# A change to a kernel

A Trainium2 kernel in raw Bass. Each change is traced through the code before it is run; then its result is given, and at the end why.

## The inputs

From the reference program:

~~~python
kernel_name = 'mk_lm_tower_d2_tok_ids768_r4_53eee7'
~~~

The reference program's inputs, by name, type and shape:

~~~text
x: int32 [16, 128]
mask_BS_i1_0: int32 [16, 128]
L0_tok_tok_table: float32 [30522, 192]
L0_tok_seg_table: float32 [2, 192]
L0_tok_pos_table: float32 [128, 192]
L0_tok_gamma: float32 [192]
L0_tok_beta: float32 [192]
L0_attn_w_norm1: float32 [192]
L0_attn_W_in: float32 [384, 192]
L0_attn_W_gate: float32 [384, 192]
L0_attn_W_xproj: float32 [128, 384]
L0_attn_W_dt: float32 [384, 96]
L0_attn_b_dt: float32 [384]
L0_attn_A_log: float32 [384, 16]
L0_attn_D_skip: float32 [384]
L0_attn_W_out: float32 [192, 384]
L0_attn_w_ffn_norm: float32 [192]
L0_attn_W_up: float32 [512, 192]
L0_attn_W_gate_ffn: float32 [512, 192]
L0_attn_W_down: float32 [192, 512]
L0_ffn_W1: float32 [8, 768, 192]
L0_ffn_b1: float32 [8, 768]
L0_ffn_W2: float32 [8, 192, 768]
L0_ffn_b2: float32 [8, 192]
L0_ffn_Wr1: float32 [192, 192]
L0_ffn_br1: float32 [192]
L0_ffn_Wr2: float32 [8, 192]
L0_ffn_br2: float32 [8]
L1_attn_c_attn_w: float32 [192, 576]
L1_attn_c_attn_b: float32 [576]
L1_attn_c_proj_w: float32 [192, 192]
L1_attn_c_proj_b: float32 [192]
L1_ffn_gate_w: float32 [16, 192]
L1_ffn_w1: float32 [16, 512, 192]
L1_ffn_w2: float32 [16, 192, 512]
L1_ffn_w3: float32 [16, 512, 192]
L1_ffn_sw1: float32 [1024, 192]
L1_ffn_sw2: float32 [192, 1024]
L1_ffn_sw3: float32 [1024, 192]
~~~

## The kernel

This version passes the check below. Parts that the changes do not touch are left out, as marked.

~~~python
from contextlib import ExitStack
import concourse.bass as bass
from concourse import mybir
F32 = mybir.dt.float32
I32 = mybir.dt.int32
BF16 = mybir.dt.bfloat16
ACT = mybir.ActivationFunctionType
ALU = mybir.AluOpType
AXX = mybir.AxisListType.X
ds = bass.ds
P = 128
B = 16
D = 192
KH = 96
CT = 4
NCH = B // CT
CN = CT * P
NST = 16
DG = 3
FF0 = 4
E0, E1 = 8, 16
EF0, EF1 = 6, 4
SF = 8
# ... lines 24 to 26 left out
LN_EPS, RMS_EPS = 1e-5, 1e-6
# ... lines 28 to 31 left out
C_ID, C_TRI, C_ONE, C_CAUSAL = 0, 128, 256, 384
# ... lines 33 to 39 left out
V_N1, V_NF, V_BR1, V_BDT, V_DSK, V_BQK, V_ALOG, V_END = 0, 2, 4, 6, 9, 12, 18, 18 + DG * NST
def tower(nc, tok, seg, tok_tab, seg_tab, pos_tab, consts, rows, cols, w_in, w_gate, w_xdt, w_xbc, w_dt, w_out,
          w_up, w_gf, w_down, w_r1, w_r2, w_qk, w_v, w_proj, w_g, w_s1, w_s3, w_s2, e0_in, e0_out, e1_in, e1_out,
          out):
    with ExitStack() as ctx:
        def sb(name, shape, dt=F32):
            return ctx.enter_context(nc.sbuf_tensor(name, shape, dt))
        def sem(name):
            return ctx.enter_context(nc.semaphore(name))
        ps = ctx.enter_context(nc.psum_tensor("ps", [P, 8, 512], F32))
        sorted_rows = [nc.dram_tensor(f"sorted{n}", (nb * P, D), F32, kind="Internal").ap() for n, nb in ((0, NB0), (1, NB1))]
        expert_rows = [nc.dram_tensor(f"expert{n}", (nb * P, D), F32, kind="Internal").ap() for n, nb in ((0, NB0), (1, NB1))]
        h_rows = sb("h_rows", [P, B, D])
        x_rows = sb("x_rows", [P, B, D])
        tok_i = sb("tok_i", [P, B], I32)
        seg_i = sb("seg_i", [P, B], I32)
        cst = sb("cst", [P, C_END])
        row = sb("row", [P, R_END])
# ... lines 58 to 89 stand in the diff
        vh = sb("vh", [P, CT])
# ... lines 91 to 111 stand in the diff
        vr = part(9216, CT * H * (HD + 1)).rearrange("p (t h d) -> p t h d", t=CT, h=H)
        sm = [part(n, H * P).rearrange("p (b a k) -> p b a k", b=4, a=3) for n in (10240, 13824)]
        pT = [part(n, H * P).rearrange("p (h q) -> p h q", h=H) for n in (11776, 15360)]
        rden = part(13312, H)
        smax = part(13328, H)
# ... lines 117 to 125 left out
        sc0 = sc1[:, :, 0:E0]
# ... lines 127 to 130 left out
        ident = cst[:, C_ID:C_ID + P]
        gamma_b = row[:, R_GAM:R_GAM + D].rearrange("p (a d) -> p a d", a=1).broadcast_to((P, CT, D))
        beta_b = row[:, R_BET:R_BET + D].rearrange("p (a d) -> p a d", a=1).broadcast_to((P, CT, D))
        pos_b = pos[:, :].rearrange("p (a d) -> p a d", a=1).broadcast_to((P, CT, D))
        bproj_b = row[:, R_BP:R_BP + D].rearrange("p (a d) -> p a d", a=1).broadcast_to((P, CT, D))
# ... lines 136 to 141 stand in the diff
        s_bb, s_cb, s_bfree, s_cfree = sem("s_bb"), sem("s_cb"), sem("s_bfree"), sem("s_cfree")
        s_decfree, s_cbfree = sem("s_decfree"), sem("s_cbfree")
        s_dec, s_scan, s_cs, s_hc, s_sumd = sem("s_dec"), sem("s_scan"), sem("s_cs"), sem("s_hc"), sem("s_sumd")
        s_y, s_yT, s_op = sem("s_y"), sem("s_yT"), sem("s_op")
        s_hf, s_hfT, s_fT = sem("s_hf"), sem("s_hfT"), sem("s_fT")
        s_gu, s_sl, s_act, s_dn = sem("s_gu"), sem("s_sl"), sem("s_act"), sem("s_dn")
        s_xn, s_xnT, s_rT, s_r1, s_hr, s_sc, s_ch = [sem(n) for n in ("s_xn", "s_xnT", "s_rT", "s_r1", "s_hr", "s_sc", "s_ch")]
        s_mask, s_rank, s_dl, s_ex, s_pos = [[sem(f"{n}{m}") for m in range(2)] for n in ("s_mask", "s_rank", "s_dl", "s_ex", "s_pos")]
        s_scat = [sem(f"s_scat{m}") for m in range(2)]
        s_w1 = [[sem(f"s_w1_{m}{k}") for k in range(2)] for m in range(2)]
        s_w2 = [[sem(f"s_w2_{m}{k}") for k in range(2)] for m in range(2)]
        s_xb = [[sem(f"s_xb_{m}{k}") for k in range(2)] for m in range(2)]
        s_w1f = [[sem(f"s_w1f_{m}{k}") for k in range(2)] for m in range(2)]
        s_w2f = [[sem(f"s_w2f_{m}{k}") for k in range(2)] for m in range(2)]
        s_xbf = [[sem(f"s_xbf_{m}{k}") for k in range(2)] for m in range(2)]
        s_bt, s_bx, s_bh, s_ba, s_by, s_yb, s_bg = [[sem(f"{n}{m}") for m in range(2)] for n in ("s_bt", "s_bx", "s_bh", "s_ba", "s_by", "s_yb", "s_bg")]
        s_ybf = [[sem(f"s_ybf_{m}{k}") for k in range(2)] for m in range(2)]
        s_yo = [[sem(f"s_yo_{m}{k}") for k in range(2)] for m in range(2)]
        s_g = [sem(f"s_g{m}") for m in range(2)]
        t_xn, t_xnT, t_xT, t_qk, t_qkT, t_v, t_vr = [sem(n) for n in ("t_xn", "t_xnT", "t_xT", "t_qk", "t_qkT", "t_v", "t_vr")]
        t_s, t_ms, t_sm, t_p, t_pt, t_pT, t_o, t_or = [sem(n) for n in ("t_s", "t_ms", "t_sm", "t_p", "t_pt", "t_pT", "t_o", "t_or")]
        t_oT, t_oTs, t_pr, t_fn, t_fnT, t_fT = [sem(n) for n in ("t_oT", "t_oTs", "t_pr", "t_fn", "t_fnT", "t_fT")]
        t_rs, t_gu, t_sl, t_act, t_dn, t_ch = [sem(n) for n in ("t_rs", "t_gu", "t_sl", "t_act", "t_dn", "t_ch")]
        s_fin, s_out = sem("s_fin"), sem("s_out")
        ctx.enter_context(nc.allow_non_contiguous_dma("small vectors"))
        block = ctx.enter_context(nc.Block())
        @block.sync
        def _(sp):
# ... lines 170 to 184 stand in the diff
                sp.dma_start(dst, zero.rearrange("p (a c) -> p a c", a=1).broadcast_to((P, nb // 4, 768)))\
                  .then_inc(s_zero, 16)
            def expert_loads(m, nb, t_in, t_out, n_in, n_out):
                sp.wait_ge(s_pos[m], 1)
                sp.wait_ge(s_scat[m], 32 * 16)
                with sp.Fori(0, nb // 2) as i:
                    for k in range(2):
                        sp.wait_ge(s_xbf[m][k], i + 1)
                        sp.nop(nofuse=True)
                        sp.dma_start(xb[k], sorted_rows[m][ds((i * 2 + k) * P, P), :]).then_inc(s_xb[m][k], 16)
                    e = [sp.value_load(eid[0:1, ds(i * 2 + k, 1)], min_val=0, max_val=t_in.shape[0] - 1) for k in range(2)]
                    for k in range(2):
                        sp.wait_ge(s_w1f[m][k], i + 1)
                        sp.nop(nofuse=True)
                        sp.dma_start(ew_in[k][:, 0:n_in], t_in[ds(e[k], 1), :, :].rearrange("a p n -> (a p) n"))\
                          .then_inc(s_w1[m][k], 16)
                    for k in range(2):
                        sp.wait_ge(s_w2f[m][k], i + 1)
# ... lines 203 to 208 stand in the diff
                sp.wait_ge(s_fin, c + 1)
                sp.dma_start(out[c * CT:(c + 1) * CT].rearrange("t p d -> p t d"), h_rows[:, c * CT:(c + 1) * CT, :])\
                  .then_inc(s_out, 16)
            sp.wait_ge(s_out, NCH * 16)
# ... lines 213 to 236 stand in the diff
                for t in range(B):
                    for r in range(2):
                        pool.indirect_dma_start(sorted_rows[m], bass.IndirectOffsetOnAxis(pos_i[:, r, t:t + 1], 0),
                                                x_rows[:, t, :], None).then_inc(s_scat[m], 16)
            def store_blocks(m, nb):
                with pool.Fori(0, nb // 2) as i:
                    for k in range(2):
                        pool.wait_ge(s_yb[m], i * 2 + k + 1)
                        pool.nop(nofuse=True)
                        pool.dma_start(expert_rows[m][ds((i * 2 + k) * P, P), :], yb[k]).then_inc(s_yo[m][k], 16)
# ... lines 247 to 258 left out
            for m, nb in ((0, NB0), (1, NB1)):
                scatter(m)
                store_blocks(m, nb)
# ... lines 262 to 310 stand in the diff
                if m:
                    act.activation(rt(7, B * ne), rt(6, B * ne), ACT.Exp)
                act.drain().then_inc(s_ex[m], 1)
            route_exp(0, E0)
            with act.Fori(0, NB0 // 2) as i:
                for k in range(2):
                    act.wait_ge(s_w2[0][k], i * 16 + 16)
                    act.wait_ge(s_bh[0], i * 2 + k + 1)
                    for f in range(EF0):
                        act.activation(hbT[k][:, f, :], ps[:, 1 + 2 * k + f // 4, (f % 4) * P:(f % 4 + 1) * P], ACT.Relu,
                                       bias=ew_out[k][:, EF0 * D + f:EF0 * D + f + 1])
                    act.drain().then_inc(s_ba[0], 1)
            with act.Fori(0, NCH) as i:
# ... lines 324 to 337 left out
                for f in range(SF):
                    act.wait_ge(t_gu, i * SF + f + 1)
                    act.activation(actT1[:, f, :], ps[:, 2 * (f % 3), :], ACT.Silu).then_inc(t_sl, 1)
# ... lines 341 to 347 left out
        def _(pe):
            def transposes(src, bank):
                for k in range(2):
                    for j in range(CT):
                        last = pe.transpose(ps[0:KH, bank + k, j * P:(j + 1) * P], src[:, j, k * KH:(k + 1) * KH], ident)
                return last
            def accumulate(o, pairs):
                for n, (lhs, rhs) in enumerate(pairs):
                    last = pe.matmul(o, lhs, rhs, start=(n == 0), stop=(n == len(pairs) - 1))
# ... lines 357 to 434 stand in the diff
                pe.matmul(ps[:, 1, 0:B * ne], cst[:, C_ONE:C_ONE + P], rt(2, B * ne), start=True, stop=True).then_inc(s_rank[m], 1)
            def expert_blocks(m, nb, fg, gated):
                for k in range(2):
                    pe.sem_inc(s_xbf[m][k], 1)
                    pe.sem_inc(s_w1f[m][k], 1)
                    pe.sem_inc(s_w2f[m][k], 1)
# ... lines 441 to 447 left out
                def pair(i, more):
                    for k in range(2):
                        pe.wait_ge(s_bx[m], i * 2 + k + 1)
                        pe.wait_ge(s_w1[m][k], i * 16 + 16)
                        for half in range(2 if gated else 1):
                            for f in range(fg):
                                bank = 1 + 2 * k + (half if gated else f // 4)
# ... lines 455 to 524 left out
            def shared_chunk(i):
                pe.wait_ge(t_fn, i + 1)
                transposes(nr, 6).then_inc(t_fnT, 1)
# ... lines 528 to 531 left out
                for f in range(SF):
                    m = slice(f * P, (f + 1) * P)
                    if f >= 3:
                        pe.wait_ge(t_act, i * SF + f - 2)
                    accumulate(ps[:, 2 * (f % 3), :], [(ws1[:, k, m], xT[:, k, :]) for k in range(2)])
                    accumulate(ps[:, 2 * (f % 3) + 1, :], [(ws3[:, k, m], xT[:, k, :]) for k in range(2)]).then_inc(t_gu, 1)
                pe.wait_ge(t_act, i * SF + SF)
# ... lines 539 to 544 stand in the diff
            route_counts(1, E1)
            expert_blocks(1, NB1, EF1, True)
        @block.vector
        def _(ve):
            def rstd(eps, rms):
# ... lines 550 to 568 left out
            def norm(dst, src, eps, rms=False):
                for j in range(CT):
                    ve.bn_stats(st[:, j, :], src[:, j, :])
                ve.drain()
                for j in range(CT):
                    ve.bn_aggr(mv[:, j, :], st[:, j, :])
                ve.drain()
                rstd(eps, rms)
                for j in range(CT):
                    if rms:
                        ve.tensor_scalar(dst[:, j, :], src[:, j, :], yy[:, j:j + 1], None, ALU.mult)
                    else:
                        ve.tensor_scalar(dst[:, j, :], src[:, j, :], mv[:, j, 0:1], yy[:, j:j + 1], ALU.subtract, ALU.mult)
            def rows_of(bank):
                return ps[:, bank:bank + 2, 0:2 * D].rearrange("p b (j d) -> p b j d", j=2)
            def quad(t):
                return t[:, :, :].rearrange("p (b j) d -> p b j d", b=2)
# ... lines 586 to 681 stand in the diff
                def et(n):
                    return rt(n, B * ne).rearrange("p (e t) -> p e t", e=ne)
                def per_tile(ap):
                    return ap.rearrange("p (t a) -> p t a", a=1).broadcast_to((P, B, ne))
# ... lines 686 to 884 left out
def kernel(**inputs):
# ... lines 886 to 928 left out
    named = dict(
        tok=a["x"].T, seg=a["mask_BS_i1_0"].T, tok_tab=a["L0_tok_tok_table"], seg_tab=a["L0_tok_seg_table"],
        pos_tab=a["L0_tok_pos_table"], consts=c, rows=rows, cols=cols,
        w_in=halves(a["L0_attn_W_in"].T), w_gate=halves(a["L0_attn_W_gate"].T),
        w_xdt=groups(wx[:KH].T), w_xbc=groups(np.concatenate([wx[KH:].T] * 3, 1)), w_dt=a["L0_attn_W_dt"].T,
        w_out=groups(a["L0_attn_W_out"].T), w_up=halves(a["L0_attn_W_up"].T), w_gf=halves(a["L0_attn_W_gate_ffn"].T),
        w_down=groups(a["L0_attn_W_down"].T), w_r1=halves(a["L0_ffn_Wr1"].T), w_r2=halves(a["L0_ffn_Wr2"].T),
        w_qk=halves(np.concatenate([strips(wa[:, :D]), strips(wa[:, D:2 * D])], 1)), w_v=halves(wa[:, 2 * D:]),
        w_proj=halves(a["L1_attn_c_proj_w"]), w_g=halves(a["L1_ffn_gate_w"].T),
        w_s1=halves(a["L1_ffn_sw1"].T), w_s3=halves(a["L1_ffn_sw3"].T), w_s2=groups(a["L1_ffn_sw2"].T),
# ... lines 939 to 946 left out
~~~

## The check

Each version is built for the chip and then run in the instruction-level simulator with its race detector on. The run must end, and the outputs must be finite and agree with the reference within bounds. A version can fail by a data race, a semaphore race, a deadlock, NaN or inf, wrong values, a read of memory that it has not written, or a refusal by the build. The simulator fills memory that was never written with NaN and refuses most reads of bytes that still belong to an earlier tile.

## Change 1, to the kernel above

~~~diff
--- before.py
+++ after.py
@@ -58,32 +58,33 @@
         col = sb("col", [P, V_END])
         pos = sb("pos", [P, D])
         sel = sb("sel", [KH, 32], BF16)
-        neg_a = sb("neg_a", [P, DG, NST])
-        diag_d = sb("diag_d", [P, DG, P])
-        win = sb("win", [KH, 2, DG * P])
-        wgate = sb("wgate", [KH, 2, DG * P])
-        wxdt = sb("wxdt", [P, DG, KH])
-        wxbc = sb("wxbc", [P, DG, KH])
-        wdt = sb("wdt", [KH, DG * P])
-        wout = sb("wout", [P, DG, D])
-        wup = sb("wup", [KH, 2, FF0 * P])
-        wgf = sb("wgf", [KH, 2, FF0 * P])
-        wdown = sb("wdown", [P, FF0, D])
-        wr1 = sb("wr1", [KH, 2, D])
+        wreg = sb("wreg", [P, 7936])
+        def carve(shapes):
+            out, at = [], 0
+            for parts, *dims in shapes:
+                n = 1
+                for d in dims:
+                    n *= d
+                ap = wreg[0:parts, at:at + n]
+                out.append(ap.rearrange("p (a b) -> p a b", a=dims[0]) if len(dims) == 2 else ap)
+                at += n
+            return out
+        win, wgate, wxdt, wxbc, wdt, wout, wup, wgf, wdown, wr1, diag_d, neg_a = carve([
+            (KH, 2, DG * P), (KH, 2, DG * P), (P, DG, KH), (P, DG, KH), (KH, DG * P), (P, DG, D), (KH, 2, FF0 * P),
+            (KH, 2, FF0 * P), (P, FF0, D), (KH, 2, D), (P, DG, P), (P, DG, NST)])
+        wqk, wv, wproj, ws1, ws3, ws2 = carve([
+            (KH, 2, 6 * P), (KH, 2, D), (KH, 2, D), (KH, 2, SF * P), (KH, 2, SF * P), (P, SF, D)])
         wr2 = sb("wr2", [KH, 2, E0])
-        wqk = sb("wqk", [KH, 2, 6 * P])
-        wv = sb("wv", [KH, 2, D])
-        wproj = sb("wproj", [KH, 2, D])
         wg = sb("wg", [KH, 2, E1])
-        ws1 = sb("ws1", [KH, 2, SF * P])
-        ws3 = sb("ws3", [KH, 2, SF * P])
-        ws2 = sb("ws2", [P, SF, D])
         ew_in = [sb(f"ew_in{k}", [KH, 2048]) for k in range(2)]
         ew_out = [sb(f"ew_out{k}", [P, EF0 * D + EF0 + D]) for k in range(2)]
         er = sb("er", [P, CT, D])
         mr = sb("mr", [P, CT, D])
         nr = sb("nr", [P, CT, D])
         xT = sb("xT", [KH, 2, CN])
+        erF = sb("erF", [P, CT, D])
+        nrF = sb("nrF", [P, CT, D])
+        xTF = sb("xTF", [KH, 2, CN])
         st = sb("st", [P, CT, 6])
         mv = sb("mv", [P, CT, 2])
         vv = sb("vv", [P, CT])
@@ -91,21 +92,21 @@
         yy = sb("yy", [P, CT])
         tt = sb("tt", [P, CT])
         ti = sb("ti", [P, CT], I32)
-        arena = sb("arena", [P, 12 * 1536])
+        arena = sb("arena", [P, 13 * 1536 + FF0 * CN])
         def part(n, words, parts=P):
             return arena[0:parts, n:n + words]
         def wide(n):
             return part(n * 1536, 1536).rearrange("p (g t) -> p g t", g=DG)
         zT, dtT, uT, tA = wide(0), wide(1), wide(2), wide(3)
-        dec, bxs, hid, hc = [wide(4), wide(5)], [wide(6), wide(7)], [wide(8), wide(9)], [wide(10), wide(11)]
-        tB = wide(8)
-        actT0 = part(8 * 1536, FF0 * CN).rearrange("p (f t) -> p f t", f=FF0)
-        hrT = part(10 * 1536, 2 * CN, KH).rearrange("p (f t) -> p f t", f=2)
+        dec, bxs, hid, hc = [wide(4), wide(5)], wide(6), [wide(7), wide(8)], [wide(9), wide(10)]
+        dtN, yT = wide(11), wide(12)
+        actT0 = part(13 * 1536, FF0 * CN).rearrange("p (f t) -> p f t", f=FF0)
         cs = sb("cs", [P, 2, CN])
-        dti = cs[0:KH, 0, :]
-        bc_r = cs[0:KH, 1, :]
+        dti = xTF[:, 0, :]
+        bc_r = xTF[:, 1, :]
+        bc_b = nrF[0:KH, 0:2, :].rearrange("p j d -> p (j d)").bitcast(BF16)[:, 0:CN]
         bc_p = sb("bc_p", [KH, CN], BF16)
-        bc_b = nr[0:KH, 0:2, :].rearrange("p j d -> p (j d)").bitcast(BF16)[:, 0:CN]
+        bc_n = sb("bc_n", [KH, CN], BF16)
         g1 = part(0, B * D).rearrange("p (t d) -> p t d", t=B)
         g2 = part(B * D, B * D).rearrange("p (t d) -> p t d", t=B)
         qkT = part(6144, 6 * CN).rearrange("p (f t) -> p f t", f=6)
@@ -136,6 +137,7 @@
         s_idx, s_wa, s_wb, s_zero, s_zz = sem("s_idx"), sem("s_wa"), sem("s_wb"), sem("s_zero"), sem("s_zz")
         s_emb = sem("s_emb")
         s_cst, s_neg = sem("s_cst"), sem("s_neg")
+        s_fsum, s_fn, s_femb = sem("s_fsum"), sem("s_fn"), sem("s_femb")
         s_hn, s_hnT, s_xT = sem("s_hn"), sem("s_hnT"), sem("s_xT")
         s_z, s_gate, s_sig, s_zs = sem("s_z"), sem("s_gate"), sem("s_sig"), sem("s_zs")
         s_xd, s_xbc, s_dti, s_bcp, s_dt, s_sp, s_u = [sem(n) for n in ("s_xd", "s_xbc", "s_dti", "s_bcp", "s_dt", "s_sp", "s_u")]
@@ -170,15 +172,13 @@
             sp.dma_start(tok_i[:, :], tok).then_inc(s_idx, 16)
             sp.dma_start(seg_i[:, :], seg).then_inc(s_idx, 16)
             first = [(cst[:, :], consts), (row[:, :], rows.broadcast_to((P, R_END))), (col[:, :], cols), (pos[:, :], pos_tab),
-                     (win[:, :, :], w_in), (wgate[:, :, :], w_gate), (wxdt[:, :, :], w_xdt), (wxbc[:, :, :], w_xbc),
-                     (wdt[:, :], w_dt), (wout[:, :, :], w_out), (wup[:, :, :], w_up), (wgf[:, :, :], w_gf),
-                     (wdown[:, :, :], w_down), (wr1[:, :, :], w_r1), (wr2[:, :, :], w_r2)]
-            later = [(wqk[:, :, :], w_qk), (wv[:, :, :], w_v), (wproj[:, :, :], w_proj), (wg[:, :, :], w_g),
-                     (ws1[:, :, :], w_s1), (ws3[:, :, :], w_s3), (ws2[:, :, :], w_s2)]
+                     (win, w_in), (wgate, w_gate), (wxdt, w_xdt), (wxbc, w_xbc),
+                     (wdt, w_dt), (wout, w_out), (wup, w_up), (wgf, w_gf),
+                     (wdown, w_down), (wr1, w_r1), (wr2[:, :, :], w_r2), (wg[:, :, :], w_g)]
+            later = [(wqk, w_qk), (wv, w_v), (wproj, w_proj),
+                     (ws1, w_s1), (ws3, w_s3), (ws2, w_s2)]
             for dst, src in first:
                 sp.dma_start(dst, src).then_inc(s_wa, 16)
-            for dst, src in later:
-                sp.dma_start(dst, src).then_inc(s_wb, 16)
             sp.wait_ge(s_zz, 1)
             for m, nb in ((0, NB0), (1, NB1)):
                 dst = sorted_rows[m].rearrange("(p n c) d -> p n (c d)", p=P, c=4)
@@ -203,6 +203,9 @@
                         sp.nop(nofuse=True)
                         sp.dma_start(ew_out[k][:, 0:n_out], t_out[ds(e[k], 1), :, :].rearrange("a p n -> (a p) n"))\
                           .then_inc(s_w2[m][k], 16)
+            sp.wait_ge(s_ch, NCH)
+            for dst, src in later:
+                sp.dma_start(dst, src).then_inc(s_wb, 16)
             expert_loads(0, NB0, e0_in, e0_out, 2 * EF0 * P, EF0 * D + EF0 + D)
             expert_loads(1, NB1, e1_in, e1_out, 4 * EF1 * P, EF1 * D)
             for c in range(NCH):
@@ -213,24 +216,48 @@
         @block.gpsimd
         def _(pool):
             pool.wait_ge(s_idx, 32)
-            for c in range(NCH):
+            def embed(c):
                 for t in range(c * CT, (c + 1) * CT):
                     pool.indirect_dma_start(h_rows[:, t, :], None, tok_tab, bass.IndirectOffsetOnAxis(tok_i[:, t:t + 1], 0))\
                         .then_inc(s_emb, 16)
                     pool.indirect_dma_start(x_rows[:, t, :], None, seg_tab, bass.IndirectOffsetOnAxis(seg_i[:, t:t + 1], 0))\
                         .then_inc(s_emb, 16)
                 pool.wait_ge(s_emb, (c + 1) * 2 * CT * 16)
+            def enter_sum(c):
+                pool.tensor_tensor(erF[:, :, :], h_rows[:, ds(c * CT, CT), :], x_rows[:, ds(c * CT, CT), :], ALU.add)
+                pool.drain()
+                pool.tensor_tensor(erF[:, :, :], erF[:, :, :], pos_b, ALU.add)
+                pool.drain().then_inc(s_fsum, 1)
+            def enter_affine(c):
+                pool.wait_ge(s_fn, c + 1)
+                pool.tensor_tensor(erF[:, :, :], erF[:, :, :], gamma_b, ALU.mult)
+                pool.drain()
+                pool.tensor_tensor(erF[:, :, :], erF[:, :, :], beta_b, ALU.add)
+                pool.drain().then_inc(s_femb, 1)
+            def scan_chunk(i, last):
+                for s in range(NST):
+                    k, n = s % 2, i * NST + s
+                    pool.wait_ge(s_scan, n + 1)
+                    pool.wait_ge(s_cs, n + 1)
+                    pool.wait_ge(s_sumd, n + 1)
+                    pool.tensor_tensor(hc[k], hid[k], cs[:, k:k + 1, :].broadcast_to((P, DG, CN)), ALU.mult)\
+                        .then_inc(s_hc, 1)
+                    pool.drain().then_inc(s_cfree, 1)
+                    if not last and s == 0:
+                        enter_sum(i + 1)
+                    if not last and s == 4:
+                        enter_affine(i + 1)
+            embed(0)
+            pool.wait_ge(s_wa, 16 * 16)
+            enter_sum(0)
+            embed(1)
+            enter_affine(0)
+            for c in range(2, NCH):
+                embed(c)
             pool.sem_inc(s_cfree, 2)
-            with pool.Fori(0, NCH) as i:
-                with pool.Fori(0, NST // 2) as q:
-                    for k in range(2):
-                        n = i * NST + q * 2 + k
-                        pool.wait_ge(s_scan, n + 1)
-                        pool.wait_ge(s_cs, n + 1)
-                        pool.wait_ge(s_sumd, n + 1)
-                        pool.tensor_tensor(hc[k], hid[k], cs[:, k:k + 1, :].broadcast_to((P, DG, CN)), ALU.mult)\
-                            .then_inc(s_hc, 1)
-                        pool.drain().then_inc(s_cfree, 1)
+            with pool.Fori(0, NCH - 1) as i:
+                scan_chunk(i, False)
+            scan_chunk(NCH - 1, True)
             def scatter(m):
                 pool.wait_ge(s_zero, 32)
                 pool.wait_ge(s_pos[m], 1)
@@ -262,49 +289,73 @@
                 gather(m, nb)
         @block.scalar
         def _(act):
-            act.wait_ge(s_wa, 15 * 16)
-            act.activation(neg_a[:, :, :], col[:, V_ALOG:V_END].rearrange("p (g s) -> p g s", g=DG), ACT.Exp).then_inc(s_neg, 1)
-            act.sem_inc(s_cbfree, 2)
-            with act.Fori(0, NCH) as i:
+            act.wait_ge(s_wa, 16 * 16)
+            act.activation(neg_a, col[:, V_ALOG:V_END].rearrange("p (g s) -> p g s", g=DG), ACT.Exp).then_inc(s_neg, 1)
+            def enter_gates(c, gs):
+                for g in gs:
+                    act.wait_ge(s_gate, c * DG + g + 1)
+                    act.activation(tA[:, g, :], ps[:, (5, 7, 6)[g], :], ACT.Sigmoid).then_inc(s_sig, 1)
+            def enter_low(c):
+                act.wait_ge(s_xd, c + 1)
+                act.activation(dti, ps[0:KH, 5, :], ACT.Copy).then_inc(s_dti, 1)
+            def enter_softplus(c):
                 for g in range(DG):
-                    act.wait_ge(s_gate, i * DG + g + 1)
-                    act.activation(tA[:, g, :], ps[:, 5 + g, :], ACT.Sigmoid).then_inc(s_sig, 1)
-                act.wait_ge(s_xd, i + 1)
-                act.activation(dti, ps[0:KH, 0, :], ACT.Copy).then_inc(s_dti, 1)
-                for g in range(DG):
-                    act.wait_ge(s_dt, i * DG + g + 1)
+                    act.wait_ge(s_dt, c * DG + g + 1)
                     bdt = col[:, V_BDT + g:V_BDT + g + 1]
                     act.activation(tA[:, g, :], ps[:, 5 + g, :], ACT.Abs, bias=bdt)
-                    act.activation(dtT[:, g, :], ps[:, 5 + g, :], ACT.Relu, bias=bdt)
+                    act.activation(dtN[:, g, :], ps[:, 5 + g, :], ACT.Relu, bias=bdt)
                 act.drain()
-                act.activation(tB, tA, ACT.Exp, scale=-1.0)
+                act.activation(tA, tA, ACT.Exp, scale=-1.0)
                 act.drain()
-                act.activation(tA, tB, ACT.Ln, bias=1.0)
+                act.activation(tA, tA, ACT.Ln, bias=1.0)
                 act.drain().then_inc(s_sp, 1)
+            def leave_silu(c, fs):
+                for f in fs:
+                    act.wait_ge(s_gu, c * FF0 + f + 1)
+                    act.activation(actT0[:, f, :], ps[:, (5, 7, 6, 5)[f], :], ACT.Silu).then_inc(s_sl, 1)
+            def leave_router(c):
+                act.wait_ge(s_r1, c + 1)
+                for k in range(2):
+                    act.activation(xT[:, k, :], ps[0:KH, 5 + k, :], ACT.Relu, bias=col[0:KH, V_BR1 + k:V_BR1 + k + 1])
+                act.drain().then_inc(s_hr, 1)
+            def scan_chunk(i, first, last):
                 act.wait_ge(s_u, i + 1)
-                with act.Fori(0, NST // 2) as q:
-                    for k in range(2):
-                        n = i * NST + q * 2 + k
-                        act.wait_ge(s_decfree, n + 1)
-                        for g in range(DG):
-                            o = dec[k][:, g, :].rearrange("p (b t) -> p b t", b=CT)
-                            s = dtT[:, g, :].rearrange("p (b t) -> p b t", b=CT)
-                            act.activation(o[:, :, 1:P], s[:, :, 1:P], ACT.Exp,
-                                           scale=neg_a[:, g, ds(q * 2 + k, 1)])
-                        act.drain().then_inc(s_dec, 1)
-                        act.wait_ge(s_cb, n + 1)
-                        act.wait_ge(s_cfree, n + 1)
-                        act.activation(cs[:, k, :], ps[:, 5 + k, :], ACT.Copy).then_inc(s_cs, 1)
-                        act.drain().then_inc(s_cbfree, 1)
+                for s in range(NST):
+                    k, n = s % 2, i * NST + s
+                    act.wait_ge(s_decfree, n + 1)
+                    for g in range(DG):
+                        o = dec[k][:, g, :].rearrange("p (b t) -> p b t", b=CT)
+                        t = dtT[:, g, :].rearrange("p (b t) -> p b t", b=CT)
+                        act.activation(o[:, :, 1:P], t[:, :, 1:P], ACT.Exp, scale=neg_a[:, g, s:s + 1])
+                    act.drain().then_inc(s_dec, 1)
+                    act.wait_ge(s_cb, n + 1)
+                    act.wait_ge(s_cfree, n + 1)
+                    act.activation(cs[:, k, :], ps[:, 1, :], ACT.Copy).then_inc(s_cs, 1)
+                    act.drain().then_inc(s_cbfree, 1)
+                    if not first:
+                        if s in (4, 5):
+                            leave_silu(i - 1, ((0, 1), (2, 3))[s - 4])
+                        if s == 9:
+                            leave_router(i - 1)
+                    if not last:
+                        if s in (11, 12):
+                            enter_gates(i + 1, ((0, 1), (2,))[s - 11])
+                        if s == 13:
+                            enter_low(i + 1)
+                        if s == 15:
+                            enter_softplus(i + 1)
                 act.wait_ge(s_y, i + 1)
-                act.activation(uT, ps[:, 2:5, :], ACT.Copy).then_inc(s_yT, 1)
-                for f in range(FF0):
-                    act.wait_ge(s_gu, i * FF0 + f + 1)
-                    act.activation(actT0[:, f, :], ps[:, 4 + f, :], ACT.Silu).then_inc(s_sl, 1)
-                act.wait_ge(s_r1, i + 1)
-                for k in range(2):
-                    act.activation(hrT[:, k, :], ps[0:KH, k, :], ACT.Relu, bias=col[0:KH, V_BR1 + k:V_BR1 + k + 1])
-                act.drain().then_inc(s_hr, 1)
+                act.activation(yT, ps[:, 2:5, :], ACT.Copy).then_inc(s_yT, 1)
+            act.sem_inc(s_cbfree, 1)
+            enter_gates(0, (0, 1, 2))
+            enter_low(0)
+            enter_softplus(0)
+            scan_chunk(0, True, False)
+            with act.Fori(1, NCH - 1) as i:
+                scan_chunk(i, False, False)
+            scan_chunk(NCH - 1, False, True)
+            leave_silu(NCH - 1, range(FF0))
+            leave_router(NCH - 1)
             def route_exp(m, ne):
                 act.wait_ge(s_dl[m], 1)
                 act.activation(rt(5, B), rt(4, B), ACT.Exp)
@@ -357,78 +408,139 @@
                 return last
             def row_slot(bank, j):
                 return ps[:, bank + j // 2, (j % 2) * D:(j % 2 + 1) * D]
-            pe.wait_ge(s_wa, 15 * 16)
+            pe.wait_ge(s_wa, 16 * 16)
             pe.wait_ge(s_cst, 1)
-            pe.sem_inc(s_sumd, 2)
-            with pe.Fori(0, NCH) as i:
-                pe.wait_ge(s_hn, i + 1)
-                transposes(nr, 0).then_inc(s_hnT, 1)
-                pe.wait_ge(s_xT, i + 1)
-                for g in range(DG):
-                    m = slice(g * P, (g + 1) * P)
-                    accumulate(ps[:, 5 + g, :], [(wgate[:, k, m], xT[:, k, :]) for k in range(2)]).then_inc(s_gate, 1)
-                for g in range(DG):
-                    m = slice(g * P, (g + 1) * P)
-                    last = accumulate(ps[:, 2 + g, :], [(win[:, k, m], xT[:, k, :]) for k in range(2)])
-                last.then_inc(s_z, 1)
-                pe.wait_ge(s_zs, i + 1)
-                accumulate(ps[0:KH, 0, :], [(wxdt[:, g, :], zT[:, g, :]) for g in range(DG)]).then_inc(s_xd, 1)
-                accumulate(ps[0:KH, 1, :], [(wxbc[:, g, :], zT[:, g, :]) for g in range(DG)]).then_inc(s_xbc, 1)
-                pe.wait_ge(s_dti, i + 1)
+            def enter_turn(c):
+                pe.wait_ge(s_hn, c + 1)
+                transposes(nrF, 5).then_inc(s_hnT, 1)
+            def enter_in(c, g):
+                m = slice(g * P, (g + 1) * P)
+                if g == 0:
+                    pe.wait_ge(s_xT, c + 1)
+                if g == 2:
+                    pe.wait_ge(s_zs, c * DG + 1)
+                accumulate(ps[:, (5, 7, 6)[g], :], [(wgate[:, k, m], xTF[:, k, :]) for k in range(2)]).then_inc(s_gate, 1)
+                if g:
+                    pe.wait_ge(s_sig, c * DG + g)
+                accumulate(ps[:, (6, 5, 7)[g], :], [(win[:, k, m], xTF[:, k, :]) for k in range(2)]).then_inc(s_z, 1)
+            def enter_low(c):
+                pe.wait_ge(s_zs, c * DG + DG)
+                accumulate(ps[0:KH, 5, :], [(wxdt[:, g, :], zT[:, g, :]) for g in range(DG)]).then_inc(s_xd, 1)
+                accumulate(ps[0:KH, 6, :], [(wxbc[:, g, :], zT[:, g, :]) for g in range(DG)]).then_inc(s_xbc, 1)
+            def enter_steps(c):
+                pe.wait_ge(s_dti, c + 1)
+                pe.wait_ge(s_bcp, c + 1)
                 for g in range(DG):
                     pe.matmul(ps[:, 5 + g, :], wdt[:, g * P:(g + 1) * P], dti, start=True, stop=True).then_inc(s_dt, 1)
-                def spread(q, k):
-                    n = i * NST + q * 2 + k
+            def leave_out(c):
+                pe.wait_ge(s_yT, c + 1)
+                for j in range(CT):
+                    last = accumulate(row_slot(5, j), [(yT[:, g, j * P:(j + 1) * P], wout[:, g, :]) for g in range(DG)])
+                last.then_inc(s_op, 1)
+            def leave_turn(c):
+                pe.wait_ge(s_hf, c + 1)
+                transposes(nr, 5).then_inc(s_hfT, 1)
+            def leave_mlp(c, f):
+                m = slice(f * P, (f + 1) * P)
+                if f == 0:
+                    pe.wait_ge(s_fT, c + 1)
+                if f >= 2:
+                    pe.wait_ge(s_act, c * FF0 + f - 1)
+                accumulate(ps[:, (5, 7, 6, 5)[f], :], [(wgf[:, k, m], xT[:, k, :]) for k in range(2)])
+                if f:
+                    pe.wait_ge(s_sl, c * FF0 + f)
+                accumulate(ps[:, (6, 5, 7, 6)[f], :], [(wup[:, k, m], xT[:, k, :]) for k in range(2)]).then_inc(s_gu, 1)
+            def leave_down(c):
+                pe.wait_ge(s_act, c * FF0 + FF0)
+                for j in range(CT):
+                    o = ps[:, (7, 5)[j // 2], (j % 2) * D:(j % 2 + 1) * D]
+                    last = accumulate(o, [(actT0[:, f, j * P:(j + 1) * P], wdown[:, f, :]) for f in range(FF0)])
+                last.then_inc(s_dn, 1)
+            def leave_turn_again(c):
+                pe.wait_ge(s_xn, c + 1)
+                transposes(nr, 6).then_inc(s_xnT, 1)
+            def leave_router(c):
+                pe.wait_ge(s_rT, c + 1)
+                for f in range(2):
+                    last = accumulate(ps[0:KH, 5 + f, :], [(wr1[:, k, f * KH:(f + 1) * KH], xT[:, k, :]) for k in range(2)])
+                last.then_inc(s_r1, 1)
+            def leave_scores(c):
+                pe.wait_ge(s_hr, c + 1)
+                for j in range(CT):
+                    last = accumulate(ps[:, 7, j * E0:(j + 1) * E0], [(xT[:, k, j * P:(j + 1) * P], wr2[:, k, :]) for k in range(2)])
+                last.then_inc(s_sc, 1)
+            def scan_chunk(i, first, last):
+                def spread(s):
+                    n = i * NST + s
                     pe.wait_ge(s_bfree, n + 1)
                     pe.nop(nofuse=True)
-                    pe.matmul(ps[:, k, :], sel[:, ds(q * 2 + k, 1)].broadcast_to((KH, P)), bc_p[:, :],
-                              start=True, stop=True).then_inc(s_bb, 1)
+                    pe.matmul(ps[:, 0, :], sel[:, s:s + 1].broadcast_to((KH, P)), bc_p[:, :], start=True, stop=True).then_inc(s_bb, 1)
                     pe.wait_ge(s_cbfree, n + 1)
                     pe.nop(nofuse=True)
-                    pe.matmul(ps[:, 5 + k, :], sel[:, ds(q * 2 + k + NST, 1)].broadcast_to((KH, P)), bc_p[:, :],
+                    pe.matmul(ps[:, 1, :], sel[:, NST + s:NST + s + 1].broadcast_to((KH, P)), bc_p[:, :],
                               start=True, stop=True).then_inc(s_cb, 1)
-                def add_state(q, k, stop=False):
-                    pe.wait_ge(s_hc, i * NST + q * 2 + k + 1)
-                    for g in range(DG):
-                        last = pe.matmul(ps[:, 2 + g, :], ident, hc[k][:, g, :], start=False, stop=stop)
-                    last.then_inc(s_sumd, 1)
                 pe.wait_ge(s_u, i + 1)
+                if not first:
+                    pe.wait_ge(s_yT, i)
+                spread(0)
                 for g in range(DG):
                     pe.matmul(ps[:, 2 + g, :], diag_d[:, g, :], zT[:, g, :], start=True, stop=False)
-                spread(0, 0)
-                spread(0, 1)
-                with pe.Fori(0, NST // 2 - 1) as q:
-                    for k in range(2):
-                        spread(q + 1, k)
-                        add_state(q, k)
-                add_state(NST // 2 - 1, 0)
-                add_state(NST // 2 - 1, 1, stop=True)
+                for s in range(NST):
+                    if s + 1 < NST:
+                        spread(s + 1)
+                    if not first:
+                        if s == 0:
+                            leave_out(i - 1)
+                        if s == 3:
+                            leave_turn(i - 1)
+                        if s in (4, 5):
+                            leave_mlp(i - 1, 2 * s - 8)
+                            leave_mlp(i - 1, 2 * s - 7)
+                        if s == 6:
+                            leave_down(i - 1)
+                        if s == 8:
+                            leave_turn_again(i - 1)
+                        if s == 9:
+                            leave_router(i - 1)
+                        if s == 10:
+                            leave_scores(i - 1)
+                    if not last:
+                        if s == 10:
+                            enter_turn(i + 1)
+                        if s == 11:
+                            if not first:
+                                pe.wait_ge(s_ch, i)
+                            enter_in(i + 1, 0)
+                            enter_in(i + 1, 1)
+                        if s == 12:
+                            enter_in(i + 1, 2)
+                        if s == 13:
+                            enter_low(i + 1)
+                        if s == 15:
+                            enter_steps(i + 1)
+                    pe.wait_ge(s_hc, i * NST + s + 1)
+                    for g in range(DG):
+                        add = pe.matmul(ps[:, 2 + g, :], ident, hc[s % 2][:, g, :], start=False, stop=(s == NST - 1))
+                    add.then_inc(s_sumd, 1)
                 pe.drain().then_inc(s_y, 1)
-                pe.wait_ge(s_yT, i + 1)
-                for j in range(CT):
-                    last = accumulate(row_slot(0, j), [(uT[:, g, j * P:(j + 1) * P], wout[:, g, :]) for g in range(DG)])
-                last.then_inc(s_op, 1)
-                pe.wait_ge(s_hf, i + 1)
-                transposes(nr, 2).then_inc(s_hfT, 1)
-                pe.wait_ge(s_fT, i + 1)
-                for f in range(FF0):
-                    m = slice(f * P, (f + 1) * P)
-                    accumulate(ps[:, 4 + f, :], [(wgf[:, k, m], xT[:, k, :]) for k in range(2)])
-                    accumulate(ps[:, f, :], [(wup[:, k, m], xT[:, k, :]) for k in range(2)]).then_inc(s_gu, 1)
-                pe.wait_ge(s_act, i * FF0 + FF0)
-                for j in range(CT):
-                    last = accumulate(row_slot(4, j), [(actT0[:, f, j * P:(j + 1) * P], wdown[:, f, :]) for f in range(FF0)])
-                last.then_inc(s_dn, 1)
-                pe.wait_ge(s_xn, i + 1)
-                transposes(nr, 6).then_inc(s_xnT, 1)
-                pe.wait_ge(s_rT, i + 1)
-                for f in range(2):
-                    last = accumulate(ps[0:KH, f, :], [(wr1[:, k, f * KH:(f + 1) * KH], xT[:, k, :]) for k in range(2)])
-                last.then_inc(s_r1, 1)
-                pe.wait_ge(s_hr, i + 1)
-                for j in range(CT):
-                    last = accumulate(ps[:, 2, j * E0:(j + 1) * E0], [(hrT[:, k, j * P:(j + 1) * P], wr2[:, k, :]) for k in range(2)])
-                last.then_inc(s_sc, 1)
+            pe.sem_inc(s_sumd, 2)
+            enter_turn(0)
+            for g in range(DG):
+                enter_in(0, g)
+            enter_low(0)
+            enter_steps(0)
+            scan_chunk(0, True, False)
+            with pe.Fori(1, NCH - 1) as i:
+                scan_chunk(i, False, False)
+            scan_chunk(NCH - 1, False, True)
+            leave_out(NCH - 1)
+            leave_turn(NCH - 1)
+            for f in range(FF0):
+                leave_mlp(NCH - 1, f)
+            leave_down(NCH - 1)
+            leave_turn_again(NCH - 1)
+            leave_router(NCH - 1)
+            leave_scores(NCH - 1)
             def route_counts(m, ne):
                 pe.wait_ge(s_mask[m], 1)
                 pe.matmul(ps[:, 0, 0:B * ne], cst[:, C_TRI:C_TRI + P], rt(2, B * ne), start=True, stop=True)
@@ -539,6 +651,7 @@
                 for j in range(CT):
                     last = accumulate(row_slot(6, j), [(actT1[:, f, j * P:(j + 1) * P], ws2[:, f, :]) for f in range(SF)])
                 last.then_inc(t_dn, 1)
+            pe.wait_ge(s_wb, 6 * 16)
             with pe.Fori(0, NCH) as i:
                 attention_chunk(i)
                 shared_chunk(i)
@@ -586,96 +699,151 @@
             ve.memset(zero, 0.0).then_inc(s_zz, 1)
             for k in range(2):
                 ve.memset(dec[k].rearrange("p g (b t) -> p (g b) t", b=CT)[:, :, 0:1], 0.0)
-            ve.wait_ge(s_wa, 15 * 16)
+            ve.wait_ge(s_wa, 16 * 16)
             ve.tensor_copy(sel[:, :], cst[0:KH, C_SEL:C_SEL + 32])
             for g in range(DG):
                 ve.tensor_scalar(diag_d[:, g, :], ident, col[:, V_DSK + g:V_DSK + g + 1], None, ALU.mult)
             ve.wait_ge(s_neg, 1)
-            ve.tensor_scalar(neg_a[:, :, :], neg_a[:, :, :], -1.0, None, ALU.mult)
+            ve.tensor_scalar(neg_a, neg_a, -1.0, None, ALU.mult)
             ve.drain().then_inc(s_cst, 1)
             ve.wait_ge(s_zero, 32)
-            ve.sem_inc(s_bfree, 2)
+            ve.sem_inc(s_bfree, 1)
             ve.sem_inc(s_decfree, 2)
-            with ve.Fori(0, NCH) as i:
-                chunk = ds(i * CT, CT)
-                ve.wait_ge(s_emb, i * (2 * CT * 16) + 2 * CT * 16)
-                ve.tensor_tensor(er[:, :, :], h_rows[:, chunk, :], x_rows[:, chunk, :], ALU.add)
-                ve.drain()
-                ve.tensor_tensor(er[:, :, :], er[:, :, :], pos_b, ALU.add)
-                ve.drain()
-                norm(er, er, LN_EPS)
-                ve.drain()
-                ve.tensor_tensor(er[:, :, :], er[:, :, :], gamma_b, ALU.mult)
-                ve.drain()
-                ve.tensor_tensor(er[:, :, :], er[:, :, :], beta_b, ALU.add)
-                ve.drain()
-                norm(mr, er, LN_EPS)
-                ve.drain()
-                norm(nr, mr, RMS_EPS, rms=True)
+            def enter_norm(c):
+                ve.wait_ge(s_fsum, c + 1)
+                norm(erF, erF, LN_EPS)
+                ve.drain().then_inc(s_fn, 1)
+            def enter_rows(c):
+                ve.wait_ge(s_femb, c + 1)
+                ve.tensor_copy(h_rows[:, ds(c * CT, CT), :], erF[:, :, :])
+                norm(nrF, erF, LN_EPS)
+                ve.drain()
+                ve.tensor_copy(x_rows[:, ds(c * CT, CT), :], nrF[:, :, :])
+            def enter_rms(c):
+                ve.drain()
+                norm(nrF, nrF, RMS_EPS, rms=True)
                 ve.drain().then_inc(s_hn, 1)
-                ve.wait_ge(s_hnT, i + 1)
+            def enter_xT(c):
+                ve.wait_ge(s_hnT, c + 1)
                 for k in range(2):
-                    ve.tensor_scalar(xT[:, k, :], ps[0:KH, k, :], col[0:KH, V_N1 + k:V_N1 + k + 1], None, ALU.mult)
+                    ve.tensor_scalar(xTF[:, k, :], ps[0:KH, 5 + k, :], col[0:KH, V_N1 + k:V_N1 + k + 1], None, ALU.mult)
                 ve.drain().then_inc(s_xT, 1)
-                ve.wait_ge(s_z, i + 1)
-                ve.wait_ge(s_sig, i * DG + DG)
-                ve.tensor_tensor(zT, ps[:, 2:5, :], tA, ALU.mult)
-                ve.drain().then_inc(s_zs, 1)
-                ve.wait_ge(s_xbc, i + 1)
-                ve.wait_ge(s_dti, i + 1)
-                ve.tensor_copy(bc_p[:, :], ps[0:KH, 1, :])
-                ve.drain()
-                ve.tensor_tensor(bc_r, ps[0:KH, 1, :], bc_p[:, :], ALU.subtract)
-                ve.drain()
+            def enter_z(c):
+                for g in range(DG):
+                    ve.wait_ge(s_z, c * DG + g + 1)
+                    ve.wait_ge(s_sig, c * DG + g + 1)
+                    ve.tensor_tensor(zT[:, g, :], ps[:, (6, 5, 7)[g], :], tA[:, g, :], ALU.mult).then_inc(s_zs, 1)
+            def enter_bc(c):
+                ve.wait_ge(s_xbc, c + 1)
+                ve.wait_ge(s_dti, c + 1)
+                ve.tensor_copy(bc_n[:, :], ps[0:KH, 6, :])
+                ve.drain()
+                ve.tensor_tensor(bc_r, ps[0:KH, 6, :], bc_n[:, :], ALU.subtract)
+                ve.drain().then_inc(s_bcp, 1)
                 ve.tensor_copy(bc_b, bc_r)
-                ve.tensor_copy(bc_p[32:64, :], bc_r[32:64, :])
+                ve.tensor_copy(bc_n[32:64, :], bc_r[32:64, :])
                 ve.drain()
                 ve.tensor_tensor(bc_r, bc_r, bc_b, ALU.subtract)
                 ve.drain()
-                ve.tensor_copy(bc_p[64:96, :], bc_r[64:96, :])
-                ve.wait_ge(s_sp, i + 1)
-                ve.tensor_tensor(dtT, dtT, tA, ALU.add)
+                ve.tensor_copy(bc_n[64:96, :], bc_r[64:96, :])
+                ve.drain()
+            def hand_over(c):
+                ve.wait_ge(s_sp, c + 1)
+                ve.tensor_copy(bc_p[:, :], bc_n[:, :])
+                ve.tensor_tensor(dtT, dtN, tA, ALU.add)
                 ve.drain()
                 ve.tensor_tensor(uT, dtT, zT, ALU.mult)
                 ve.drain().then_inc(s_u, 1)
-                with ve.Fori(0, NST // 2) as q:
-                    for k in range(2):
-                        n = i * NST + q * 2 + k
-                        ve.wait_ge(s_bb, n + 1)
-                        ve.tensor_tensor(bxs[k], uT, ps[:, k:k + 1, :].broadcast_to((P, DG, CN)), ALU.mult)
-                        ve.drain().then_inc(s_bfree, 1)
-                        ve.wait_ge(s_dec, n + 1)
-                        ve.wait_ge(s_cfree, n + 1)
-                        ve.tensor_tensor_scan(hid[k].rearrange("p g t -> p (g t)"), dec[k].rearrange("p g t -> p (g t)"),
-                                              bxs[k].rearrange("p g t -> p (g t)"), 0.0, ALU.mult, ALU.add).then_inc(s_scan, 1)
-                        ve.drain().then_inc(s_decfree, 1)
-                ve.wait_ge(s_op, i + 1)
-                ve.tensor_tensor(quad(mr), quad(mr), rows_of(0), ALU.add)
-                ve.drain()
-                ve.tensor_tensor(er[:, :, :], er[:, :, :], mr[:, :, :], ALU.add)
+            def leave_rows(c):
+                ve.wait_ge(s_op, c + 1)
+                chunk = ds(c * CT, CT)
+                ve.tensor_tensor(quad(mr), x_rows[:, chunk, :].rearrange("p (b j) d -> p b j d", b=2), rows_of(5), ALU.add)
+                ve.drain()
+                ve.tensor_tensor(er[:, :, :], h_rows[:, chunk, :], mr[:, :, :], ALU.add)
                 norm(nr, mr, RMS_EPS, rms=True)
                 ve.drain().then_inc(s_hf, 1)
-                ve.wait_ge(s_hfT, i + 1)
+            def leave_xT(c):
+                ve.wait_ge(s_hfT, c + 1)
                 for k in range(2):
-                    ve.tensor_scalar(xT[:, k, :], ps[0:KH, 2 + k, :], col[0:KH, V_NF + k:V_NF + k + 1], None, ALU.mult)
+                    ve.tensor_scalar(xT[:, k, :], ps[0:KH, 5 + k, :], col[0:KH, V_NF + k:V_NF + k + 1], None, ALU.mult)
                 ve.drain().then_inc(s_fT, 1)
-                for f in range(FF0):
-                    ve.wait_ge(s_sl, i * FF0 + f + 1)
-                    ve.tensor_tensor(actT0[:, f, :], actT0[:, f, :], ps[:, f, :], ALU.mult).then_inc(s_act, 1)
-                ve.wait_ge(s_dn, i + 1)
-                ve.tensor_tensor(quad(er), quad(er), rows_of(4), ALU.add)
-                ve.drain()
-                ve.tensor_copy(h_rows[:, chunk, :], er[:, :, :])
+            def leave_act(c, fs):
+                for f in fs:
+                    ve.wait_ge(s_sl, c * FF0 + f + 1)
+                    ve.tensor_tensor(actT0[:, f, :], actT0[:, f, :], ps[:, (6, 5, 7, 6)[f], :], ALU.mult).then_inc(s_act, 1)
+            def leave_norm(c):
+                ve.wait_ge(s_dn, c + 1)
+                for b, bank in ((0, 7), (1, 5)):
+                    ve.tensor_tensor(er[:, 2 * b:2 * b + 2, :], er[:, 2 * b:2 * b + 2, :],
+                                     ps[:, bank, 0:2 * D].rearrange("p (j d) -> p j d", j=2), ALU.add)
+                ve.drain()
+                ve.tensor_copy(h_rows[:, ds(c * CT, CT), :], er[:, :, :])
                 norm(nr, er, LN_EPS)
                 ve.drain().then_inc(s_xn, 1)
-                ve.tensor_copy(x_rows[:, chunk, :], nr[:, :, :])
-                ve.wait_ge(s_xnT, i + 1)
+                ve.tensor_copy(x_rows[:, ds(c * CT, CT), :], nr[:, :, :])
+            def leave_rT(c):
+                ve.wait_ge(s_xnT, c + 1)
                 ve.tensor_copy(xT[:, :, :], ps[0:KH, 6:8, :])
                 ve.drain().then_inc(s_rT, 1)
-                ve.wait_ge(s_sc, i + 1)
-                ve.tensor_tensor(sc0[:, chunk, :], ps[:, 2, 0:CT * E0].rearrange("p (j e) -> p j e", e=E0),
+            def leave_scores(c):
+                ve.wait_ge(s_sc, c + 1)
+                ve.tensor_tensor(sc0[:, ds(c * CT, CT), :], ps[:, 7, 0:CT * E0].rearrange("p (j e) -> p j e", e=E0),
                                  row[:, R_BR2:R_BR2 + E0].rearrange("p (a e) -> p a e", a=1).broadcast_to((P, CT, E0)), ALU.add)
                 ve.drain().then_inc(s_ch, 1)
+            def scan_chunk(i, first, last):
+                hand_over(i)
+                for s in range(NST):
+                    k, n = s % 2, i * NST + s
+                    ve.wait_ge(s_bb, n + 1)
+                    ve.tensor_tensor(bxs, uT, ps[:, 0:1, :].broadcast_to((P, DG, CN)), ALU.mult)
+                    ve.drain().then_inc(s_bfree, 1)
+                    ve.wait_ge(s_dec, n + 1)
+                    ve.wait_ge(s_cfree, n + 1)
+                    ve.tensor_tensor_scan(hid[k].rearrange("p g t -> p (g t)"), dec[k].rearrange("p g t -> p (g t)"),
+                                          bxs.rearrange("p g t -> p (g t)"), 0.0, ALU.mult, ALU.add).then_inc(s_scan, 1)
+                    ve.drain().then_inc(s_decfree, 1)
+                    if not first:
+                        if s == 1:
+                            leave_rows(i - 1)
+                        if s == 3:
+                            leave_xT(i - 1)
+                        if s in (4, 5):
+                            leave_act(i - 1, ((0, 1), (2, 3))[s - 4])
+                        if s == 6:
+                            leave_norm(i - 1)
+                        if s == 8:
+                            leave_rT(i - 1)
+                        if s == 10:
+                            leave_scores(i - 1)
+                    if not last:
+                        if s == 2:
+                            enter_norm(i + 1)
+                        if s == 7:
+                            enter_rows(i + 1)
+                        if s == 9:
+                            enter_rms(i + 1)
+                        if s == 10:
+                            enter_xT(i + 1)
+                        if s == 12:
+                            enter_z(i + 1)
+                        if s == 14:
+                            enter_bc(i + 1)
+            enter_norm(0)
+            enter_rows(0)
+            enter_rms(0)
+            enter_xT(0)
+            enter_z(0)
+            enter_bc(0)
+            scan_chunk(0, True, False)
+            with ve.Fori(1, NCH - 1) as i:
+                scan_chunk(i, False, False)
+            scan_chunk(NCH - 1, False, True)
+            leave_rows(NCH - 1)
+            leave_xT(NCH - 1)
+            leave_act(NCH - 1, range(FF0))
+            leave_norm(NCH - 1)
+            leave_rT(NCH - 1)
+            leave_scores(NCH - 1)
             def route(m, ne, nb, sc):
                 def te(n):
                     return rt(n, B * ne).rearrange("p (t e) -> p t e", t=B)
~~~

### Trace

1. Hunks in order.
 - Weights: one `wreg` [P, 7936] carved twice; new `erF`, `nrF`, `xTF`.
 - Arena becomes 13*1536+2048 words. `bxs` is single; `hid`, `hc` move; `dtN`, `yT` are new; `dti`, `bc_r` alias `xTF`, and `bc_b` aliases `nrF`; `bc_n` is new.
 - Semaphores `s_fsum`, `s_fn`, `s_femb` are added.
 - SP: `first` has 16 entries, `later` has 6 and waits on `s_ch`.
 - Pool: embedding sums and affine join the scan.
 - ACT, PE, DVE: chunk i's scan is interleaved with leave(i-1) and enter(i+1). Banks 0 and 1 hold B and C, banks 2-4 the sum, banks 5-7 the side work.
 - PE waits for `s_wb` 96 before attention.

2. Carving. The first set is 768+768+288+288+384+576+1024+1024+768+384+384+48 = 6704 words. The second is 1536+384+384+2048+2048+1536 = 7936, exactly `wreg`. Separate weights took 14640 words, so 6704 are saved. Added are 2560 (the F buffers), 3584 (arena) and 256 (`bc_n`), 6400 in all. SBUF use shrinks.

3. Can the second set overwrite live weights? SP waits `s_ch` >= 4, raised by DVE after `s_sc`. PE read `wr1` before `s_r1`, which leads through ACT's `s_hr` to `s_sc`. Matmuls complete in program order, so earlier weights are finished too. ACT's last `neg_a` read precedes its `s_dec` increment, which DVE awaited. `wr2` and `wg` lie outside.

4. Load counts. `first` is 4+4+4+4 = 16, and Pool, ACT, PE and DVE wait for 256. `later` gives 96, and PE waits 96. Any older wait on `s_wb` would stand in lines left out (455 to 524 or elsewhere). The old total was 112, so an unchanged wait for 112 could not be met; no printed line shows one. This stays an open risk.

5. Prologue. Pool loads chunk 0, waits `s_emb` 128, sums into `erF`, and raises `s_fsum`=1. DVE normalises and raises `s_fn`=1. Pool loads chunk 1, applies the affine, and raises `s_femb`=1. DVE copies to `h_rows`, norms into `nrF`, copies to `x_rows`, and after a drain does RMS in place. Each embed waits out its own DMAs, so no later DMA can fill a count. `erF` is new, so Pool's early start cannot touch the zero source, wherever that sits.

6. Input projection, c=0. Gate banks are (5,7,6) and win banks (6,5,7), the same on PE, ACT and DVE. Gate0 goes to 5 and win0 to 6. Gate1 goes to 7; win1 goes to 5 after `s_sig`>=1. Gate2 goes to 6 after `s_zs`>=1; win2 goes to 7 after `s_sig`>=2. Low outputs go to 5 and 6 after `s_zs`>=3, when DVE has awaited all three sigmoids. Step matmuls overwrite 5, 6, 7 after `s_dti` and `s_bcp`; DVE raises `s_bcp` after its second read of bank 6. Every reuse has its reader behind it.

7. Does `dti` destroy a live `xTF`? ACT writes it after `s_xd`, later in PE order than all projection matmuls. `bc_r` is written after `s_xbc`. The next `enter_xT` follows `s_hnT`, issued after the step matmuls that read `dti`. `bc_b` in `nrF` is written after the transposes, and the next `enter_rows` is on the same engine, behind the drains of `enter_bc`.

8. Hand-over. `bc_p` is overwritten after `s_sp`; ACT reaches softplus only after `s_cb` of state 15, so both spreads have read it. `dtT` was last read by ACT's exponentials before `s_sp`. `dtN` and `tA` are refilled by ACT after `s_u` of the current chunk. `zT` is rewritten by DVE in slot 12, after `s_bb` increments that follow the diagonal matmuls in PE order.

9. Scan ring. `s_bfree` and `s_cbfree` start at 1, one bank each; state n waits n+1, meaning n-1 was read. `hid`, `hc`, `cs` and `dec` have two slots with initial count 2. At n=0 and 1 waits pass at once; at n=2, `s_cfree`>=3 needs Pool state 0 and `s_sumd`>=3 needs add 0; at n=63 the waits of 64 need state 61. Single `bxs` is written and scanned by DVE alone, with a drain between.

10. Middle chunk i=1, leaving chunk 0. Slot 0: `leave_out` fills 5 and 6 after `s_yT`>=1, which ACT raises after its softplus reads. DVE reads them in slot 1. Slot 3 transposes go to 5 and 6 after `s_hf`. Slot 4: gate0 5, up0 6, gate1 7, and up1 goes to 5 after `s_sl`>=1. Slot 5: gate2 goes to 6 after `s_act`>=1, up2 to 7 after `s_sl`>=2, gate3 to 5 after `s_act`>=2, up3 to 6 after `s_sl`>=3. ACT uses (5,7,6,5) and DVE (6,5,7,6), which match.

11. Continued: the down projection writes 7 and 5 after `s_act`>=4; DVE's last multiply followed silu3's read of 5. Slot 8 transposes use 6 and 7 after `s_xn`. Slot 9 router uses 5 and 6 after `s_rT`. Slot 10 scores use 7 after `s_hr`; `enter_turn` uses 5 and 6. In slot 11 gate1 reuses bank 7, and `pe.wait_ge(s_ch, i)` =1 guarantees that DVE read the scores.

12. Is there a wait cycle? PE issues spread(s+1) before its side work, so ACT and DVE can enter slot s+1. In slot 4 PE waits for ACT's silu0, whose main part needs C of state 4, spread in slot 3. In slot 12 PE waits for `z0`; DVE needs projections from slot 11. DVE's `z2` needs ACT slot 12, which needs C of state 12 and Pool state 10, both issued earlier. `leave_scores` on DVE precedes its `s_hnT` wait, matching PE. Slot 15 step matmuls precede the add; ACT's softplus waits for them only. DVE slot 2 waits for Pool's slot 0 sum, Pool's slot 4 for DVE slot 2, and DVE slot 7 for Pool slot 4. No cycle closes.

13. Accumulation and ends. Each of banks 2-4 has one diagonal start; reuse waits `s_yT` >= i. `yT` is rewritten after `s_y`, later in PE order than the old `leave_out`. The tail order agrees on all three engines. `s_ch` ends at 4. Route counts reuse banks 0 and 1 after the readers are joined through `s_hc` and DVE.

14. Values and legality. `mr` = stored norm plus projection and `er` = stored embedding plus `mr`, as the old sum was. `xT` holds the router activations after `s_r1`. `dec` keeps its slots and zeroed first columns. Pool operands are SBUF only; DVE takes one PSUM input at a time. Row groups are 384 of a bank's 512 words.

15. Weighing. No printed line gives a race, a cycle or a wrong value. The riskiest new access is gate1's write to bank 7 in slot 11, closed by `pe.wait_ge(s_ch, i)`; the residual doubt is an unseen `s_wb` wait, which would hang. The forecast is that this version should pass.

Verdict before the run: it passes the check (chance of passing: 77 in 100).

### Result

The version passed the check.

## Why change 1 passed

A near version deadlocked:

~~~text
DeadlockException: Deadlock detected!
simulate(): machine quiescent with 10 timeline(s) still parked — deadlock:
  Core 0: PE waits for ACT, ACT waits for PE.
  The program has branches, so an instruction said to be still to come may never run.
  Core 0: PE is stuck at I-2047 (EventSemaphore, just before kernel.py:480): s_cbfree (Sem130) is 13 and must be >= 14. ACT I-1233 (Drain, just before kernel.py:329) would add 1, but comes 8 instructions after I-1224, where ACT is stuck; 35 more instructions would add to it.
[cut]
~~~

From that version to this one:

~~~diff
--- before.py
+++ after.py
@@ -339,6 +339,6 @@
                             leave_router(i - 1)
                     if not last:
-                        if s == 11:
-                            enter_gates(i + 1, (0, 1, 2))
+                        if s in (11, 12):
+                            enter_gates(i + 1, ((0, 1), (2,))[s - 11])
                         if s == 13:
                             enter_low(i + 1)
~~~

The order most easily broken is the gate handshake around PE's run-ahead. PE slot s issues `spread(s + 1)` before its side work, and that spread waits `s_cbfree` >= n+1. `s_cbfree` starts at 1, and ACT adds 1 per state before that slot's side work.

In the near version ACT ran `enter_gates(i + 1, (0, 1, 2))` in slot 11. PE issues gate 2 only in slot 12, behind `spread(13)`. That spread needs 14, but states 0 to 11 give 1+12 = 13, matching "s_cbfree (Sem130) is 13 and must be >= 14". The drain that would add 1 is ACT's state 12, behind ACT's stuck instruction. The message does not name ACT's wait; it is likely `s_gate` for g=2.

This version uses `((0, 1), (2,))[s - 11]`. In slot 11 PE's `spread(12)` needs 13, which ACT's slot 11 drain has supplied before its gate waits, so gates 0 and 1 arrive. ACT's state 12 drain then releases `spread(13)`. Gate 2 also waits `s_zs`, raised by DVE's `enter_z` in slot 12; its first product needs only sigmoid 0 and win0, both from slot 11. The rule comes from the code and the message: a wait may not depend on work that its partner issues behind a count this engine adds only later.

On a chip. No chip run of this version is shown, and a pass in the simulator leaves that open.

The trace in hindsight. The forecast was right. Step 12 decided it: PE spreads s+1 first, and "DVE's `z2` needs ACT slot 12" places gate 2 in the right slot. It never tested ACT's slot 11 wait against PE's `spread(12)` and `spread(13)`, the place where the near version broke, so "No cycle closes" was right but only partly shown. Step 15 named another risk, bank 7 under `s_ch`, which does hold. The recounts agree: 6704, 7936, 14640 and 6400 words, 256 and 96 for the loads, and state 61 at n=63. Step 4 rested on left-out lines; the pass settles that no unmet `s_wb` wait hangs the run.

To carry over. When side work is interleaved into a ring where one engine issues the next slot's item first, place each wait no earlier than its producer's slot. Check the ring count that the producer must pass before it issues that work.
